# A change to a kernel

A Trainium2 kernel in raw Bass. Each change is traced through the code before it is run; then its result is given, and at the end why.

## The inputs

From the reference program:

~~~python
kernel_name = 'mk_hybrid_d1_jaxref_r8_7b8462'
~~~

The reference program's inputs, by name, type and shape:

~~~text
L0_attn_a_x: float32 [2, 1024, 128]
L0_attn_a_Wq: float32 [128, 1024]
L0_attn_a_Wkv: float32 [128, 128]
L0_attn_a_Wout: float32 [1024, 128]
L0_attn_a_bout: float32 [128]
L0_attn_a_rel_emb: float32 [32, 16]
L0_attn_b_qkv_w: float32 [128, 384]
L0_attn_b_qkv_b: float32 [384]
L0_attn_b_w1_write: float32 [128, 64]
L0_attn_b_w2_write: float32 [128, 64]
L0_attn_b_w1_read: float32 [128, 64]
L0_attn_b_w2_read: float32 [128, 64]
L0_attn_b_kv_geo_w: float32 [128, 256]
L0_attn_b_out_w: float32 [128, 128]
L0_attn_b_out_b: float32 [128]
L0_attn_b_kv_gate: float32 []
L0_attn_b_mem_scale: float32 [16]
L0_attn_b_decay_logits: float32 [16]
L0_ffn_router_w: float32 [128, 8]
L0_ffn_w1: float32 [8, 128, 512]
L0_ffn_b1: float32 [8, 512]
L0_ffn_w2: float32 [8, 512, 128]
L0_ffn_b2: float32 [8, 128]
~~~

## The kernel

This version passes the check below. Parts that the changes do not touch are left out, as marked.

~~~python
import numpy as np
import concourse.bass as bass
from concourse import mybir
from contextlib import ExitStack
F32 = mybir.dt.float32
F32R = mybir.dt.float32r
BF16 = mybir.dt.bfloat16
I32 = mybir.dt.int32
ALU = mybir.AluOpType
ACT = mybir.ActivationFunctionType
AX = mybir.AxisListType
P = 128
BATCH, SEQ, D = 2, 1024, 128
TOK = BATCH * SEQ
TILES = TOK // P
QT = SEQ // P
BANK = 512
BLK = BANK // P
EPS = 1e-5
MASKED = 1e30
A_HEADS, A_DH = 16, 64
BUCKETS, MAX_DIST = 32, 128
BIAS_W = 2 * P
BIAS_M = P + BIAS_W - 1
B_HEADS, B_DH = 16, 8
GRP = 4
REP = P // (GRP * B_DH)
PAIRS = 21
ROWS = 7 * B_HEADS
E, F, CAP = 8, 512, TOK // 8
FB = F // P
SLOTS = E * CAP
DW = D + 4
class Chain:
    def __init__(self, eng, sem):
        self.eng, self.sem, self.n = eng, sem, 0
    def __call__(self, ins):
        self.n += 1
        ins.then_inc(self.sem, 1)
        self.eng.wait_ge(self.sem, self.n)
class Phase:
    def __init__(self, nc, name):
        self.nc, self.name = nc, name
    def __enter__(self):
        self.ctx, self.used = ExitStack(), []
        return self
    def sem(self, name):
        sem = self.ctx.enter_context(self.nc.semaphore(f"{self.name}_{name}"))
        self.used.append(sem)
        return sem
    def psum(self, name, shape):
        return self.ctx.enter_context(self.nc.psum_tensor(f"{self.name}_{name}", shape, F32))
    def sb(self, name, shape, dt=F32):
        return self.ctx.enter_context(self.nc.sbuf_tensor(f"{self.name}_{name}", shape, dt))
    def block(self):
        return self.ctx.enter_context(self.nc.Block())
    def __exit__(self, *a):
        out = self.ctx.__exit__(*a)
# ... lines 59 to 119 stand in the diff
                act.wait_ge(var_ready, k + 1)
# ... lines 121 to 141 stand in the diff
                link(ins)
                rows = slice(parts[k].start, parts[k].stop)
                nc.vector.tensor_scalar(var[:, rows], mv[:, rows, 1], EPS, None, ALU.add).then_inc(var_ready, 1)
            def inverse(k):
                rows = slice(parts[k].start, parts[k].stop)
                dve.wait_ge(dev_ready, k + 1)
                link(nc.vector.reciprocal(rstd[:, rows], dev[:, rows]))
            def normal(c):
                for i in range(c * BLK, (c + 1) * BLK):
# ... lines 151 to 186 stand in the diff
            link(nc.vector.reciprocal(m5[:, :], m4[:, :]))
# ... lines 188 to 198 stand in the diff
    GROUPS = SETS * QT
    UNITS = GROUPS * HS
    RING, SLOTS_S, RUN = 4, 3, 3
# ... lines 202 to 209 left out
    def place(g):
        n = g // QT
        return n // 2, n % 2
# ... lines 213 to 240 left out
    slot, kinds = {}, []
    for t in TICKS:
        for kind, key in in_turn(*t):
            slot[kind, key] = len(kinds)
            kinds.append((kind, key))
    with Phase(nc, name) as ph:
        score = [ph.psum(f"score{i}", [P, 2 * BANK]) for i in range(2)]
        bank = [ph.psum(f"slot{i}", [P, BANK]) for i in range(SLOTS_S)]
# ... lines 249 to 255 left out
        wide = [ph.sb(f"wide{i}", [P, BANK]) for i in range(2)]
# ... lines 257 to 259 left out
        slot_filled, moved_a, moved_b = ph.sem("slot_filled"), ph.sem("moved_a"), ph.sem("moved_b")
        copied, high_done, queries_ready = ph.sem("copied"), ph.sem("high_done"), ph.sem("queries_ready")
        inverted, widened, spread = (ph.sem(n) for n in ("inverted", "widened", "spread"))
        summed, scaled, added = (ph.sem(n) for n in ("summed", "scaled", "added"))
        block = ph.block()
# ... lines 265 to 279 left out
            def open_slot(u):
                if u >= SLOTS_S:
                    pe.wait_ge(*emptied(u - SLOTS_S))
                return bank[u % SLOTS_S]
# ... lines 284 to 309 left out
            def turn(g, i, half):
                dst = open_slot(slot["ab"[half], (g, i)])
                if i == 0:
                    pe.wait_ge(exp_done, (g + 1) * HS)
                for jj in range(BLK):
                    ins = nc.tensor.transpose(dst[:, jj * P:(jj + 1) * P], probs(g)[:, 2 * jj + half, i * P:(i + 1) * P], ident[:, :])
                ins.then_inc(slot_filled, 1)
# ... lines 317 to 479 left out
        def _(pool):
# ... lines 481 to 488 left out
            def widen(g):
# ... lines 490 to 492 left out
                nc.gpsimd.tensor_copy(wide[g % 2][:, :].rearrange("p (h d) -> p h d", h=HS),
                                      rinv[g % 2][:, :].unsqueeze(2).to_broadcast([P, HS, A_DH])).then_inc(widened, 1)
# ... lines 495 to 497 left out
            for g in range(GROUPS):
# ... lines 499 to 503 left out
                    copies(pool, "weights")
                if g == 2:
# ... lines 506 to 512 stand in the diff
    T_STEPS = tuple((c, kt) for c in range(SEQ // BANK) for kt in range((c + 1) * HALF))
    PER = len(S_STEPS)
    GROUPS = BATCH * NG
    STEPS = GROUPS * PER
    LAG = 10
    VW = V9.shape[-1]
    RING, SLOTS_S = 4, 3
# ... lines 520 to 535 left out
    chunk_ends = [n for n in range(STEPS) if ends_chunk(n)]
    def turns_max(n):
        m = n + LAG - 1
        return m if 0 <= m < STEPS and half_of(m) is not None else None
    def turns_out(n):
        k = n - 2
        return k if 0 <= k < STEPS and ends_chunk(k) else None
    def s_part(m):
        qt, c = S_STEPS[m % PER]
# ... lines 545 to 559 stand in the diff
        bank = [ph.psum(f"slot{i}", [P, BANK]) for i in range(SLOTS_S)]
        pv = ph.psum("pv", [P, BANK])
# ... lines 562 to 565 left out
        both = ph.sb("both", [P, GRP, HALF])
# ... lines 567 to 569 left out
        slot_filled, slot_free = ph.sem("slot_filled"), ph.sem("slot_free")
        joined, high, max_ready = ph.sem("joined"), ph.sem("high"), ph.sem("max_ready")
# ... lines 572 to 578 stand in the diff
        def tile_of(m):
            return m // PER * QT + S_STEPS[m % PER][0]
        def place(m):
            G = m // PER
            return G // NG, G % NG
        @block.tensor
# ... lines 585 to 592 stand in the diff
                j = tile_of(m)
                if a == 0 and c == 0:
# ... lines 595 to 600 left out
                if second or not is_small(m):
                    ins.then_inc(slot_filled, 1)
# ... lines 603 to 636 left out
            def turn(u, blocks):
                dst = open_slot(u)
                for j in range(HALF):
                    ins = nc.tensor.transpose(dst[:, j * P:(j + 1) * P], blocks[:, j, :], ident[:, :])
                ins.then_inc(slot_filled, 1)
            for n in range(-LAG, STEPS + 3):
# ... lines 643 to 658 left out
                if turns_max(n) is not None:
                    k = turns_max(n)
                    pe.wait_ge(max_ready, halves_before[k] + 1)
                    turn(slot["max", k], cols[k // PER % 2][:, half_of(k) * HALF:(half_of(k) + 1) * HALF, :])
                if turns_out(n) is not None:
# ... lines 664 to 669 stand in the diff
                qt, c, w = s_part(m)
                u = slot["s", m, a]
                dve.wait_ge(slot_filled, u + 1)
# ... lines 673 to 675 left out
                if qt // HALF == c:
                    ins = nc.vector.tensor_tensor_reduce(out=s, in0=s, in1=later[:, BANK - w:], scale=1.0, scalar=3e38,
                                                         op0=ALU.add, op1=ALU.min, accum_out=found)
                    if second or not is_small(m):
                        ins.then_inc(slot_free, 1)
                else:
                    nc.vector.tensor_reduce(found, s, AX.X, ALU.min).then_inc(slot_free, 1)
            def finish_max(m):
# ... lines 684 to 690 stand in the diff
                    dve.wait_ge(joined, G + 1)
                    found = both[:, :, :]
                found = found.rearrange("p a q -> p q a")
                dst = cols[G % 2][:, half * HALF:(half + 1) * HALF, :].rearrange("p q (a r) -> p q a r", a=GRP)
                nc.vector.tensor_scalar(dst[:, :, :, 0].bitcast(F32R), found, -1.0, None, ALU.mult).then_inc(high, 1)
                dve.wait_ge(high, h + 1)
                nc.vector.scalar_tensor_tensor(dst[:, :, :, 1], found, -1.0, dst[:, :, :, 0], ALU.mult, ALU.subtract).then_inc(max_ready, 1)
            def place_shift(k):
                u, half = slot["max", k], half_of(k)
                dve.wait_ge(slot_filled, u + 1)
# ... lines 701 to 705 left out
                dve.sem_inc(slot_free, 1)
            def normalize(k):
# ... lines 708 to 710 left out
                dve.wait_ge(slot_filled, u + 1)
                got = bank[u % SLOTS_S][:, :].rearrange("p (j a r) -> p j a r", j=HALF, a=GRP)
                r = rinv[i % 2]
                nc.vector.reciprocal(r[:, :, :], got[:, :, :, B_DH]).then_inc(inverted, 1)
                dve.wait_ge(inverted, i + 1)
                at = b * QT + c * HALF
# ... lines 717 to 722 stand in the diff
                    for a in range(GRP):
                        row_least(m, a)
                    if half_of(m) is not None:
                        finish_max(m)
                if turns_max(n) is not None:
# ... lines 728 to 733 stand in the diff
                c, kt, lo = t_part(n)
                act.wait_ge(st_done, 2 * n + pair + 1)
# ... lines 736 to 739 left out
            for n in range(0, STEPS + 1):
# ... lines 741 to 743 left out
                if n >= 1 and ends_chunk(n - 1):
                    i = chunks_before[n - 1]
                    act.wait_ge(pv_done, n)
# ... lines 747 to 752 stand in the diff
                b, g = j // QT // NG, j // QT % NG
                at = b * SEQ + j % QT * P
                if j >= RING:
                    last = max(m for m in range((j - RING) // QT * PER, ((j - RING) // QT + 1) * PER) if tile_of(m) == j - RING)
                    pool.wait_ge(slot_filled, slot["s", last, GRP - 1] + 1)
                nc.gpsimd.tensor_tensor(alone[j % RING][:, :, :], QS4[:, g, at:at + P].bitcast(F32).unsqueeze(1).to_broadcast([P, GRP, P]),
                                        hmask.unsqueeze(2).to_broadcast([P, GRP, P]), ALU.mult).then_inc(q_alone, 1)
            made = 0
            for n in range(-LAG, STEPS):
                need = tile_of(min(n + LAG + 1, STEPS - 1)) + 3
                while made < min(need, GROUPS * QT):
# ... lines 764 to 770 stand in the diff
                        pool.wait_ge(exp_done, 2 * n + pair + 1)
# ... lines 772 to 780 stand in the diff
        turned, moved, y_done, summed = ph.sem("turned"), ph.sem("moved"), ph.sem("y_done"), ph.sem("summed")
        block = ph.block()
        @block.tensor
        def _(pe):
            def turn(c):
                for j in range(BLK):
# ... lines 787 to 816 stand in the diff
    ident = col["ident"]
    lo, hi = COLS["bucket"]
    with Phase(nc, "open") as ph:
        stats, mv = ph.sb("stats", [P, TILES, 6]), ph.sb("mv", [P, TILES, 2])
        var, dev, rstd = ph.sb("var", [P, TILES]), ph.sb("dev", [P, TILES]), ph.sb("rstd", [P, TILES])
        g_ps = ph.psum("g", [P, BANK])
        bank = [ph.psum(f"bank{i}", [P, BANK]) for i in range(2)]
# ... lines 824 to 829 left out
        chain, var_ready, dev_ready = ph.sem("chain"), ph.sem("var_ready"), ph.sem("dev_ready")
        xn_ready, turned, copied = ph.sem("xn_ready"), ph.sem("turned"), ph.sem("copied")
# ... lines 832 to 834 left out
        block = ph.block()
# ... lines 836 to 913 left out
            def deviation(b):
                act.wait_ge(var_ready, b + 1)
                nc.scalar.activation(dev[:, tiles(b)], var[:, tiles(b)], ACT.Sqrt).then_inc(dev_ready, 1)
            def copy(c):
                act.wait_ge(turned, c + 1)
                b, at = c // 2, 1 + (c % 2) * BANK
                nc.scalar.activation(xnT[:, b, at:at + BANK], bank[c % 2][:, :], ACT.Copy).then_inc(copied, 1)
# ... lines 921 to 955 left out
            def inverse(b):
                dve.wait_ge(dev_ready, b + 1)
                link(nc.vector.reciprocal(rstd[:, tiles(b)], dev[:, tiles(b)]))
            def normal(c):
                for i in range(c * BLK, (c + 1) * BLK):
                    nc.vector.tensor_scalar(xn[:, i, 0:D], X[:, i, :], mv[:, i, 0:1], rstd[:, i:i + 1],
                                            ALU.subtract, ALU.mult).then_inc(xn_ready, 1)
# ... lines 963 to 988 left out
            nc.vector.tensor_copy(upper_bf[:, :], col["upper"])
            nc.vector.tensor_scalar(xn[:, :, D].bitcast(I32), col["spare"], -1.0, None, ALU.add)
            nc.vector.tensor_copy(ones_bf[:, :], col["ones"])
def experts(nc, name, X, gate, b1T, w1, w2, b2, weights, sent, xe_dram, ye_dram, ident, out):
    with Phase(nc, name) as ph:
        RING = 2
# ... lines 995 to 1002 left out
        turned, xeT_ready, h_done = ph.sem("turned"), ph.sem("xeT_ready"), ph.sem("h_done")
        relu_act, relu_dve, y_done, ye_ready = ph.sem("relu_act"), ph.sem("relu_dve"), ph.sem("y_done"), ph.sem("ye_ready")
# ... lines 1005 to 1008 left out
        block = ph.block()
        @block.gpsimd
        def _(pool):
            for e in range(E):
                pool.wait_ge(ye_ready, e + 1)
                for c in range(2):
                    token = xe[:, 2 * e + c, D:D + 1].bitcast(I32)
                    pool.indirect_dma_start(out=ye_dram[:, :], out_offset=bass.IndirectOffsetOnAxis(ap=token, axis=0),
                                            in_=ye[e % RING][:, c, :], in_offset=None).then_inc(returned[e % RING], 16)
# ... lines 1018 to 1036 left out
            def turn(e):
                pe.wait_ge(xe_ready[e], 16)
                if e >= RING:
                    pe.wait_ge(xeT_ready, e - RING + 1)
                for c in range(2):
                    ins = nc.tensor.transpose(t_ps[e % RING][:, c * P:(c + 1) * P], xe[:, 2 * e + c, 0:D], ident[:, :])
                ins.then_inc(turned, 1)
# ... lines 1044 to 1075 left out
            def copy(e):
                act.wait_ge(turned, e + 1)
                if e >= RING:
                    act.wait_ge(h_done, 2 * (e - RING) + 2)
                nc.scalar.activation(xeT[e % RING][:, :], t_ps[e % RING][:, :], ACT.Copy).then_inc(xeT_ready, 1)
# ... lines 1081 to 1119 left out
def value_blocks(room):
    return room[:, 0:TILES * B_HEADS * 32].rearrange("p (t h d) -> p t h d", t=TILES, h=B_HEADS)
# ... lines 1122 to 1139 left out
        V9 = value_blocks(room)
# ... lines 1141 to 1143 left out
        bank = [ph.psum(f"bank{i}", [P, BANK]) for i in range(NB)]
        acc, flip = ph.psum("acc", [P, BANK]), ph.psum("flip", [P, BATCH, BLK, 64])
        g_done, g_moved, chain = ph.sem("g_done"), ph.sem("g_moved"), ph.sem("chain")
        lines, squared, made = ph.sem("lines"), ph.sem("squared"), ph.sem("made")
        read_ready = ph.sem("read_ready")
        turned, used = ph.sem("turned"), ph.sem("used")
        summed, inverted, scaled_read = ph.sem("summed"), ph.sem("inverted"), ph.sem("scaled_read")
        scored, s_moved, flipped = ph.sem("scored"), ph.sem("s_moved"), ph.sem("flipped")
        nz, ez, dec_exp = ph.sem("nz"), ph.sem("ez"), ph.sem("dec_exp")
        mv = ph.sb("mv", [P, TILES, 2])
        var, dev, rstd = ph.sb("var", [P, TILES]), ph.sb("dev", [P, TILES]), ph.sb("rstd", [P, TILES])
        var_ready, dev_ready = ph.sem("var_ready"), ph.sem("dev_ready")
        xn_ready, x_turned, copied = ph.sem("xn_ready"), ph.sem("x_turned"), ph.sem("copied")
        turns = [acc[:, :], flip[:, :, :, :].rearrange("p b j k -> p (b j k)")]
        NC = TILES // BLK
        zeroed, shifted, q_done, q_ready = ph.sem("zeroed"), ph.sem("shifted"), ph.sem("q_done"), ph.sem("q_ready")
        NG, NK = H // GRP, 3
# ... lines 1161 to 1175 left out
        block = ph.block()
# ... lines 1177 to 1316 left out
            def deviation(b):
                tiles = slice(b * QT, (b + 1) * QT)
                act.wait_ge(var_ready, b + 1)
                nc.scalar.activation(dev[:, tiles], var[:, tiles], ACT.Sqrt).then_inc(dev_ready, 1)
            def copy(c):
                act.wait_ge(x_turned, c + 1)
                b, at = c // 2, 1 + (c % 2) * BANK
                nc.scalar.activation(xnT[:, b, at:at + BANK], turns[c % 2], ACT.Copy).then_inc(copied, 1)
# ... lines 1325 to 1403 left out
            def variance(b):
                for i in range(b * QT, (b + 1) * QT):
                    ins = nc.vector.bn_aggr(mv[:, i, :], stats[:, i, :])
                link(ins)
                tiles = slice(b * QT, (b + 1) * QT)
                nc.vector.tensor_scalar(var[:, tiles], mv[:, tiles, 1], EPS, None, ALU.add).then_inc(var_ready, 1)
            def inverse(b):
                tiles = slice(b * QT, (b + 1) * QT)
                dve.wait_ge(dev_ready, b + 1)
                link(nc.vector.reciprocal(rstd[:, tiles], dev[:, tiles]))
            def normal(c):
                for i in range(c * BLK, (c + 1) * BLK):
                    nc.vector.tensor_scalar(xn[:, i, 0:D], X[:, i, :], mv[:, i, 0:1], rstd[:, i:i + 1],
                                            ALU.subtract, ALU.mult).then_inc(xn_ready, 1)
# ... lines 1418 to 1567 left out
COLS, at = {}, 0
# ... lines 1569 to 1583 left out
    put("prio", np.tile(E - np.arange(E), (P, TILES)))
# ... lines 1585 to 1593 left out
    copy = (r // B_DH) % REP
# ... lines 1595 to 1603 left out
        half = BUCKETS // 2
# ... lines 1605 to 1611 left out
def build(nc, t, out):
    ctx = ExitStack()
    with ctx:
        def sb(name, shape, dt=F32):
            return ctx.enter_context(nc.sbuf_tensor(name, shape, dt))
        def dram(name, shape):
            return nc.dram_tensor(name, shape, F32, kind="Internal")
        X, xn, xnT = sb("X", [P, TILES, D]), sb("xn", [P, TILES, DW]), sb("xnT", [P, BATCH, SEQ + 1])
        tab = sb("tab", [P, TABLE_W])
        col = {k: tab[:, lo:hi] for k, (lo, hi) in COLS.items()}
        ident = col["ident"]
        upper_bf, ones_bf = sb("upper_bf", [P, P], BF16), sb("ones_bf", [P, P], BF16)
        wkv = sb("wkv", [P, 2, 2, A_DH])
        woa, bouta = sb("woa", [P, A_HEADS * A_DH // P, D]), sb("bouta", [P, D])
        router, b1T = sb("router", [P, E]), sb("b1T", [P, FB, E])
# ... lines 1627 to 1629 left out
        wob, boutb = sb("wob", [P, 1, D]), sb("boutb", [P, D])
        kv_gate, scale_row, decay = sb("kv_gate", [P, 1]), sb("scale_row", [P, B_HEADS]), sb("decay", [P, 1])
        slot, gate = sb("slot", [P, TILES], I32), sb("gate", [P, TILES])
        stats = sb("stats", [P, TILES, 6])
        bias_dram = dram("bias_by_query_and_key", [A_HEADS * P, BIAS_W])
        by_dist_dram = dram("bias_by_distance", [B_HEADS, BIAS_M])
        xe_dram, ye_dram = ([dram(f"{n}{k}", [SLOTS + TOK, w]) for k in range(2)] for n, w in (("to_experts", DW), ("from_experts", D)))
        def row(a, n, offset=0):
# ... lines 1638 to 1643 left out
        ph = attn.enter_context(Phase(nc, "setup"))
# ... lines 1645 to 1714 left out
                pool.wait_ge(cleared, 8)
        raw_0 = attn.enter_context(nc.sbuf_tensor("raw_0", [P, BANK], F32))
# ... lines 1717 to 1723 stand in the diff
                def loads(block):
                    @block.sync
                    def _(sp):
                        for e in range(E):
# ... lines 1728 to 1741 stand in the diff
            later = a.enter_context(nc.sbuf_tensor("later", [P, BANK], F32))
            cols = [a.enter_context(nc.sbuf_tensor(f"cols{i}", [P, QT, P], F32)) for i in range(2)]
            QS4 = a.enter_context(nc.sbuf_tensor("QS4", [P, B_HEADS // GRP, TOK], F32R))
            with nc.sbuf_tensor("q_rest", [P, B_HEADS // GRP, TOK], F32) as q_rest:
                pass
            KS4 = a.enter_context(nc.sbuf_tensor("KS4", [P, B_HEADS // GRP, TOK], F32R))
            room = a.enter_context(nc.sbuf_tensor("room", [P, 2 * TILES * PAIRS * B_HEADS], F32))
# ... lines 1749 to 1754 left out
            geometry(nc, X, stats, xn, xnT, geow[:, :], col["sel"].rearrange("p (g h) -> p g h", g=3), decay, scale_row, kv_gate, gate_b, ident,
# ... lines 1756 to 1768 stand in the diff
                sp.wait_ge(stored, 16 * (TILES // BLK))
# ... lines 1770 to 1786 left out
~~~

## The check

Each version is built for the chip and then run in the instruction-level simulator with its race detector on. The run must end, and the outputs must be finite and agree with the reference within bounds. A version can fail by a data race, a semaphore race, a deadlock, NaN or inf, wrong values, a read of memory that it has not written, or a refusal by the build. The simulator fills memory that was never written with NaN and refuses most reads of bytes that still belong to an earlier tile.

## Change 1, to the kernel above

~~~diff
--- before.py
+++ after.py
@@ -59,61 +59,84 @@
         for sem in self.used:
             self.nc.sync.sem_clear(sem)
         return out
-def dispatch(nc, name, X, stats, xn, xnT, ident, router, consts, slot, gate, xe_dram, sent, loads):
-    upper, ones_bf, prio, spare_e, spare = consts
+class Routing:
+    def __init__(self, room, consts, slot):
+        self.upper, self.ones_bf, self.prio, self.spare_e, self.spare = consts
+        self.slot = slot
+        TE = TILES * E
+        self.rank, self.best, self.mask, self.kept, self.row = (room[:, i * TE:(i + 1) * TE].rearrange("p (t e) -> p t e", e=E) for i in range(5))
+        at = 5 * TE
+        self.mask_bf = room[:, at:at + TE // 2].bitcast(BF16).rearrange("p (t e) -> p t e", e=E)
+        at += TE // 2
+        self.var, self.rstd, self.m1, self.m2, self.found = (room[:, at + i * TILES:at + (i + 1) * TILES] for i in range(5))
+        at += 5 * TILES
+        self.mv = room[:, at:at + 2 * TILES].rearrange("p (t k) -> p t k", k=2)
+def chunk(x, c):
+    return x[:, c * BLK:(c + 1) * BLK]
+def wide(x):
+    return x.unsqueeze(2).to_broadcast([P, BLK, E])
+def count_places(nc, route, c, out):
+    nc.tensor.matmul(out, route.upper[:, :], chunk(route.mask_bf, c), start=True, stop=False)
+    for i in range(c * BLK):
+        nc.tensor.matmul(out, route.ones_bf[:, :], route.mask_bf[:, i:i + 1, :].to_broadcast([P, BLK, E]), start=False, stop=False)
+    for s in range(1, BLK):
+        ins = nc.tensor.matmul(out[:, s:BLK, :], route.ones_bf[:, :], route.mask_bf[:, c * BLK:(c + 1) * BLK - s, :], start=False, stop=s == BLK - 1)
+    return ins
+def dispatch(nc, name, X, stats, xn, xnT, ident, router, route, first, gate, xe_dram, sent, loads):
     NC = TILES // BLK
+    CHUNKS = range(first, NC)
     with Phase(nc, name) as ph:
-        mv = ph.sb("mv", [P, TILES, 2])
-        var, dev, rstd = ph.sb("var", [P, TILES]), ph.sb("dev", [P, TILES]), ph.sb("rstd", [P, TILES])
-        rank, best, ex = (ph.sb(n, [P, TILES, E]) for n in ("rank", "best", "ex"))
-        mask, mask_bf = ph.sb("mask", [P, TILES, E]), ph.sb("mask_bf", [P, TILES, E], BF16)
-        kept, row = ph.sb("kept", [P, TILES, E]), ph.sb("row", [P, TILES, E])
-        m1, m2, m3, m4, m5, found = (ph.sb(n, [P, TILES]) for n in ("m1", "m2", "m3", "m4", "m5", "found"))
+        mv, var, rstd, rank, best, mask, mask_bf = route.mv, route.var, route.rstd, route.rank, route.best, route.mask, route.mask_bf
+        kept, row, m1, m2, found, slot = route.kept, route.row, route.m1, route.m2, route.found, route.slot
+        dev, ex = ph.sb("dev", [P, TILES]), ph.sb("ex", [P, TILES, E])
+        m3, m4, m5 = (ph.sb(n, [P, TILES]) for n in ("m3", "m4", "m5"))
         bank = [ph.psum(f"bank{i}", [P, BANK]) for i in range(NC)]
-        logit = ph.psum("logit", [P, BANK // E, E])
+        logit = [ph.psum(f"logit{i}", [P, BANK // E, E]) for i in range(2)]
         count = [ph.psum(f"count{i}", [P, BANK // E, E]) for i in range(2)]
         chain, var_ready, dev_ready = ph.sem("chain"), ph.sem("var_ready"), ph.sem("dev_ready")
         xn_ready, turned, copied, routed = ph.sem("xn_ready"), ph.sem("turned"), ph.sem("copied"), ph.sem("routed")
         masked, counted, placed, ranked, exped = (ph.sem(n) for n in ("masked", "counted", "placed", "ranked", "exped"))
         block = ph.block()
         loads(block)
-        parts = (range(0, 2 * BLK), range(2 * BLK, TILES))
-        def chunk(x, c):
-            return x[:, c * BLK:(c + 1) * BLK]
+        parts = (range(0, 2 * BLK), range(2 * BLK, TILES)) if first == 0 else tuple(range(c * BLK, (c + 1) * BLK) for c in CHUNKS)
+        def nth(c):
+            return c - first + 1
         @block.tensor
         def _(pe):
             def turn(c):
                 for j in range(BLK):
                     i = c * BLK + j
-                    pe.wait_ge(xn_ready, i + 1)
+                    pe.wait_ge(xn_ready, i - first * BLK + 1)
                     ins = nc.tensor.transpose(bank[c][:, j * P:(j + 1) * P], xn[:, i, 0:D], ident[:, :])
                 ins.then_inc(turned, 1)
             def logits(c):
-                pe.wait_ge(copied, c + 1)
+                pe.wait_ge(copied, nth(c))
                 for i in range(c * BLK, (c + 1) * BLK):
                     at = 1 + (i % QT) * P
-                    ins = nc.tensor.matmul(logit[:, i, :], xnT[:, i // QT, at:at + P], router[:, :], start=True, stop=True)
+                    ins = nc.tensor.matmul(logit[c % 2][:, i, :], xnT[:, i // QT, at:at + P], router[:, :], start=True, stop=True)
                 ins.then_inc(routed, 1)
             def counts(c):
-                out = count[c % 2]
-                pe.wait_ge(masked, c + 1)
-                if c >= 2:
-                    pe.wait_ge(placed, c - 1)
-                nc.tensor.matmul(out[:, 0:BLK, :], upper[:, :], chunk(mask_bf, c), start=True, stop=False)
-                for i in range(c * BLK):
-                    nc.tensor.matmul(out[:, 0:BLK, :], ones_bf[:, :], mask_bf[:, i:i + 1, :].to_broadcast([P, BLK, E]), start=False, stop=False)
-                for s in range(1, BLK):
-                    ins = nc.tensor.matmul(out[:, s:BLK, :], ones_bf[:, :], mask_bf[:, c * BLK:(c + 1) * BLK - s, :], start=False, stop=s == BLK - 1)
-                ins.then_inc(counted, 1)
-            turn(0)
-            logits(0)
-            counts(0)
-            turn(1)
-            for c in range(1, NC):
-                logits(c)
-                if c + 1 < NC:
-                    turn(c + 1)
-                counts(c)
+                pe.wait_ge(masked, nth(c))
+                if c >= first + 2:
+                    pe.wait_ge(placed, nth(c) - 2)
+                count_places(nc, route, c, count[c % 2][:, 0:BLK, :]).then_inc(counted, 1)
+            if first == 0:
+                turn(0)
+                logits(0)
+                counts(0)
+                turn(1)
+                for c in range(1, NC):
+                    logits(c)
+                    if c + 1 < NC:
+                        turn(c + 1)
+                    counts(c)
+            else:
+                for c in CHUNKS:
+                    turn(c)
+                for c in CHUNKS:
+                    logits(c)
+                for c in CHUNKS:
+                    counts(c)
         @block.scalar
         def _(act):
             def deviation(k):
@@ -121,21 +144,22 @@
                 rows = slice(parts[k].start, parts[k].stop)
                 nc.scalar.activation(dev[:, rows], var[:, rows], ACT.Sqrt).then_inc(dev_ready, 1)
             def copy(c):
-                act.wait_ge(turned, c + 1)
+                act.wait_ge(turned, nth(c))
                 b, at = c // (QT // BLK), 1 + (c % (QT // BLK)) * BANK
                 nc.scalar.activation(xnT[:, b, at:at + BANK], bank[c][:, :], ACT.Copy).then_inc(copied, 1)
             deviation(0)
-            copy(0)
-            deviation(1)
-            for c in range(1, NC):
+            if first:
+                deviation(1)
+            copy(first)
+            if not first:
+                deviation(1)
+            for c in CHUNKS[1:]:
                 copy(c)
-            act.wait_ge(ranked, NC)
+            act.wait_ge(ranked, len(CHUNKS))
             nc.scalar.activation(ex[:, :, :], rank[:, :, :], ACT.Exp).then_inc(exped, 1)
         @block.vector
         def _(dve):
             link = Chain(dve, chain)
-            def wide(x):
-                return x.unsqueeze(2).to_broadcast([P, BLK, E])
             def variance(k):
                 for i in parts[k]:
                     ins = nc.vector.bn_aggr(mv[:, i, :], stats[:, i, :])
@@ -151,36 +175,46 @@
                     nc.vector.tensor_scalar(xn[:, i, 0:D], X[:, i, :], mv[:, i, 0:1], rstd[:, i:i + 1],
                                             ALU.subtract, ALU.mult).then_inc(xn_ready, 1)
             def choose(c):
-                dve.wait_ge(routed, c + 1)
-                link(nc.vector.tensor_reduce(chunk(m1, c), chunk(logit, c), AX.X, ALU.max))
-                nc.vector.tensor_tensor(chunk(rank, c), chunk(logit, c), wide(chunk(m1, c)), ALU.subtract).then_inc(ranked, 1)
-                dve.wait_ge(ranked, c + 1)
-                link(nc.vector.scalar_tensor_tensor(chunk(best, c), chunk(rank, c), 0.0, chunk(prio, c), ALU.is_equal, ALU.mult))
+                dve.wait_ge(routed, nth(c))
+                link(nc.vector.tensor_reduce(chunk(m1, c), chunk(logit[c % 2], c), AX.X, ALU.max))
+                nc.vector.tensor_tensor(chunk(rank, c), chunk(logit[c % 2], c), wide(chunk(m1, c)), ALU.subtract).then_inc(ranked, 1)
+                dve.wait_ge(ranked, nth(c))
+                link(nc.vector.scalar_tensor_tensor(chunk(best, c), chunk(rank, c), 0.0, chunk(route.prio, c), ALU.is_equal, ALU.mult))
                 link(nc.vector.tensor_reduce(chunk(m2, c), chunk(best, c), AX.X, ALU.max))
                 nc.vector.tensor_tensor(chunk(mask_bf, c), chunk(best, c), wide(chunk(m2, c)), ALU.is_equal).then_inc(masked, 1)
                 link(nc.vector.tensor_tensor(chunk(mask, c), chunk(best, c), wide(chunk(m2, c)), ALU.is_equal))
             def place(c):
                 here = count[c % 2][:, 0:BLK, :]
-                dve.wait_ge(counted, c + 1)
+                dve.wait_ge(counted, nth(c))
                 nc.vector.scalar_tensor_tensor(chunk(kept, c), here, float(CAP), chunk(mask, c), ALU.is_le, ALU.mult)
-                link(nc.vector.tensor_tensor(chunk(row, c), here, chunk(spare_e, c), ALU.subtract))
+                link(nc.vector.tensor_tensor(chunk(row, c), here, chunk(route.spare_e, c), ALU.subtract))
                 link(nc.vector.tensor_tensor(chunk(row, c), chunk(row, c), chunk(kept, c), ALU.mult))
                 link(nc.vector.tensor_reduce(chunk(found, c), chunk(row, c), AX.X, ALU.add))
-                nc.vector.scalar_tensor_tensor(chunk(slot, c), chunk(found, c), -1.0, chunk(spare, c), ALU.add, ALU.add).then_inc(placed, 1)
+                nc.vector.scalar_tensor_tensor(chunk(slot, c), chunk(found, c), -1.0, chunk(route.spare, c), ALU.add, ALU.add).then_inc(placed, 1)
             variance(0)
-            nc.vector.tensor_scalar(xn[:, :, D].bitcast(I32), spare[:, :], -(SLOTS + 1.0), None, ALU.add)
-            inverse(0)
-            normal(0)
-            variance(1)
-            normal(1)
-            inverse(1)
-            choose(0)
-            place(0)
-            normal(2)
-            normal(3)
-            for c in range(1, NC):
-                choose(c)
-                place(c)
+            if first == 0:
+                nc.vector.tensor_scalar(xn[:, :, D].bitcast(I32), route.spare[:, :], -(SLOTS + 1.0), None, ALU.add)
+                inverse(0)
+                normal(0)
+                variance(1)
+                normal(1)
+                inverse(1)
+                choose(0)
+                place(0)
+                normal(2)
+                normal(3)
+                for c in range(1, NC):
+                    choose(c)
+                    place(c)
+            else:
+                variance(1)
+                inverse(0)
+                normal(first)
+                inverse(1)
+                normal(first + 1)
+                for c in CHUNKS:
+                    choose(c)
+                    place(c)
             dve.wait_ge(exped, 1)
             nc.vector.tensor_reduce(m3[:, :], ex[:, :, :], AX.X, ALU.max)
             link(nc.vector.tensor_reduce(m4[:, :], ex[:, :, :], AX.X, ALU.add))
@@ -188,11 +222,15 @@
             nc.vector.tensor_tensor(gate[:, :], m3[:, :], m5[:, :], ALU.mult)
         @block.gpsimd
         def _(pool):
-            for i in range(TILES):
-                if i % BLK == 0:
-                    pool.wait_ge(placed, i // BLK + 1)
-                pool.indirect_dma_start(out=xe_dram[:, :], out_offset=bass.IndirectOffsetOnAxis(ap=slot[:, i:i + 1], axis=0),
-                                        in_=xn[:, i, :], in_offset=None).then_inc(sent, 16)
+            if first:
+                send_tiles(nc, range(BLK, first * BLK), route, xn, xe_dram, sent)
+            for c in CHUNKS:
+                pool.wait_ge(placed, nth(c))
+                send_tiles(nc, range(c * BLK, (c + 1) * BLK), route, xn, xe_dram, sent)
+def send_tiles(nc, tiles, route, xn, xe_dram, sent):
+    for i in tiles:
+        nc.gpsimd.indirect_dma_start(out=xe_dram[:, :], out_offset=bass.IndirectOffsetOnAxis(ap=route.slot[:, i:i + 1], axis=0),
+                                     in_=xn[:, i, :], in_offset=None).then_inc(sent, 16)
 def attention_a(nc, name, xnT, wq, KH, KL, Vd, bias_near, woa, X, stats, ident, raw_0, QS_0, bias_loaded, biased, copies, beside):
     HS = 8
     SETS = BATCH * A_HEADS // HS
@@ -506,7 +544,7 @@
                     copies(pool, "bias", 1)
                 if g == 3:
                     copies(pool, "lines")
-def attention_b(nc, name, QS4, KS4, V9, O_all, ident, hmask, ones_r, later, cols, bias_out):
+def attention_b(nc, name, QS4, KS4, V9, O_all, ident, hmask, ones_r, later, cols, bias_out, X, stats, w_out, xn, xnT, router, route):
     NG = B_HEADS // GRP
     HALF = BANK // P
     S_STEPS = tuple((qt, c) for qt in range(QT) for c in range(1 + qt // HALF))
@@ -545,15 +583,20 @@
         return qt, c, min(BANK, P * (qt + 1) - c * BANK)
     def is_small(m):
         return s_part(m)[2] <= BANK // 2
-    slot, opened = {}, 0
+    END = STEPS - LAG
+    BESIDE = {END: (("ot", 0),), END + 1: (("y", 0), ("ot", 1)), END + 2: (("y", 1),), END + 5: (("xt", 0),),
+              END + 6: (("xt", 1), ("logit", 0)), END + 7: (("count", 0), ("logit", 1)), END + 8: (("count", 1),)}
+    slot, opened, by_other = {}, 0, {}
     for n in range(-LAG, STEPS + 3):
         if n + LAG < STEPS:
             for a in range(GRP):
                 slot["s", n + LAG, a] = opened
                 opened += a % 2 or not is_small(n + LAG)
-        for kind, k in (("max", turns_max(n)), ("out", turns_out(n))):
+        for kind, k in (("max", turns_max(n)), ("out", turns_out(n))) + BESIDE.get(n, ()):
             if k is not None:
                 slot[kind, k] = opened
+                if kind not in ("max", "out"):
+                    by_other[opened] = (kind, k)
                 opened += 1
     with Phase(nc, name) as ph:
         st = ph.psum("st", [P, GRP, BANK])
@@ -572,7 +615,19 @@
         shift_ready = ph.sem("shift_ready")
         st_done, exp_done, masked = ph.sem("st_done"), ph.sem("exp_done"), ph.sem("masked")
         pv_done, out_ready, inverted = ph.sem("pv_done"), ph.sem("out_ready"), ph.sem("inverted")
+        oT = [xnT[:, 1, 1 + i * BANK:1 + (i + 1) * BANK] for i in range(2)]
+        half, slope = ph.sb("half", [P, QT]), ph.sb("slope", [P, QT])
+        x_biased, oT_ready, summed, var_ready, guessed = (ph.sem(n) for n in ("x_biased", "oT_ready", "summed", "var_ready", "guessed"))
+        xn_ready, xnT_ready, ranked, marked, placed, chain = (ph.sem(n) for n in ("xn_ready", "xnT_ready", "ranked", "marked", "placed", "chain"))
+        freed_by = {"ot": oT_ready, "y": summed, "xt": xnT_ready, "logit": ranked, "count": placed}
         block = ph.block()
+        def own_frees(u):
+            return u + 1 - sum(v <= u for v in by_other)
+        def emptied(u):
+            if u in by_other:
+                kind, c = by_other[u]
+                return freed_by[kind], c + 1
+            return slot_free, own_frees(u)
         def t_part(n):
             c, kt = T_STEPS[n % PER]
             return c, kt, max(0, kt * P - c * BANK)
@@ -585,8 +640,33 @@
         def _(pe):
             def open_slot(u):
                 if u >= SLOTS_S:
-                    pe.wait_ge(slot_free, u - SLOTS_S + 1)
+                    pe.wait_ge(*emptied(u - SLOTS_S))
                 return bank[u % SLOTS_S]
+            def turn_out(c):
+                if c == 0:
+                    pe.wait_ge(*emptied(slot["out", chunk_ends[2 * NG - 1]]))
+                turn(slot["ot", c], O_all[:, c * BLK:(c + 1) * BLK, :])
+            def project(c):
+                dst = open_slot(slot["y", c])
+                pe.wait_ge(oT_ready, c + 1)
+                for j in range(BLK):
+                    ins = nc.tensor.matmul(dst[:, j * P:(j + 1) * P], oT[c][:, j * P:(j + 1) * P], w_out[:, :], start=True, stop=True)
+                ins.then_inc(slot_filled, 1)
+            def turn_normal(c):
+                pe.wait_ge(xn_ready, c + 1)
+                turn(slot["xt", c], xn[:, c * BLK:(c + 1) * BLK, 0:D])
+            def logits(c):
+                dst = open_slot(slot["logit", c])
+                pe.wait_ge(xnT_ready, c + 1)
+                for j in range(BLK):
+                    at = 1 + c * BANK + j * P
+                    ins = nc.tensor.matmul(dst[:, j * E:(j + 1) * E], xnT[:, 0, at:at + P], router[:, :], start=True, stop=True)
+                ins.then_inc(slot_filled, 1)
+            def counts(c):
+                dst = open_slot(slot["count", c])
+                pe.wait_ge(marked, c + 1)
+                count_places(nc, route, c, dst[:, 0:BLK * E].rearrange("p (t e) -> p t e", e=E)).then_inc(slot_filled, 1)
+            beside = {"ot": turn_out, "y": project, "xt": turn_normal, "logit": logits, "count": counts}
             def scores(m, a):
                 b, g = place(m)
                 qt, c, w = s_part(m)
@@ -664,6 +744,8 @@
                     k = turns_out(n)
                     pe.wait_ge(out_ready, chunks_before[k] + 1)
                     turn(slot["out", k], OT[chunks_before[k] % 2][:, :].rearrange("p (j q) -> p j q", j=HALF))
+                for kind, c in BESIDE.get(n, ()):
+                    beside[kind](c)
         @block.vector
         def _(dve):
             def row_least(m, a):
@@ -684,7 +766,7 @@
                 half = half_of(m)
                 G = m // PER
                 h = halves_before[m]
-                dve.wait_ge(slot_free, slot["s", m, GRP - 1] + 1)
+                dve.wait_ge(*emptied(slot["s", m, GRP - 1]))
                 found = least[G % 2][:, 0, :, half * HALF:(half + 1) * HALF]
                 if half:
                     nc.vector.tensor_tensor(both[:, :, :], found, least[G % 2][:, 1, :, HALF:], ALU.min).then_inc(joined, 1)
@@ -717,6 +799,57 @@
                 dst = O_all[:, at:at + HALF, g * GRP * B_DH:(g + 1) * GRP * B_DH].rearrange("p j (a d) -> p j a d", a=GRP)
                 nc.vector.tensor_tensor(dst, got[:, :, :, 0:B_DH], r[:, :, :].unsqueeze(3).to_broadcast([P, HALF, GRP, B_DH]),
                                         ALU.mult).then_inc(slot_free, 1)
+            link = Chain(dve, chain)
+            def add_out(c):
+                u = slot["y", c]
+                dve.wait_ge(slot_filled, u + 1)
+                dve.wait_ge(x_biased, 1)
+                x = X[:, c * BLK:(c + 1) * BLK, :]
+                nc.vector.tensor_tensor(x, x, bank[u % SLOTS_S][:, :].rearrange("p (j d) -> p j d", j=BLK), ALU.add).then_inc(summed, 1)
+                dve.wait_ge(summed, c + 1)
+                for i in range(c * BLK, (c + 1) * BLK):
+                    ins = nc.vector.bn_stats(stats[:, i, :], X[:, i, :])
+                link(ins)
+            def variance():
+                for i in range(QT):
+                    ins = nc.vector.bn_aggr(route.mv[:, i, :], stats[:, i, :])
+                link(ins)
+                nc.vector.memset(half[:, :], -0.5)
+                nc.vector.tensor_scalar(route.var[:, 0:QT], route.mv[:, 0:QT, 1], EPS, None, ALU.add).then_inc(var_ready, 1)
+            def inverse():
+                r = route.rstd[:, 0:QT]
+                dve.wait_ge(guessed, 1)
+                for _ in range(2):
+                    link(nc.vector.tensor_tensor(slope[:, :], r, route.var[:, 0:QT], ALU.mult))
+                    link(nc.vector.scalar_tensor_tensor(slope[:, :], slope[:, :], -0.5, r, ALU.mult, ALU.mult))
+                    link(nc.vector.scalar_tensor_tensor(r, slope[:, :], 1.5, r, ALU.add, ALU.mult))
+            def normal(c):
+                for i in range(c * BLK, (c + 1) * BLK):
+                    ins = nc.vector.tensor_scalar(xn[:, i, 0:D], X[:, i, :], route.mv[:, i, 0:1], route.rstd[:, i:i + 1], ALU.subtract, ALU.mult)
+                ins.then_inc(xn_ready, 1)
+            def choose(c):
+                u = slot["logit", c]
+                got = bank[u % SLOTS_S][:, 0:BLK * E].rearrange("p (t e) -> p t e", e=E)
+                rank, best = chunk(route.rank, c), chunk(route.best, c)
+                dve.wait_ge(slot_filled, u + 1)
+                link(nc.vector.tensor_reduce(chunk(route.m1, c), got, AX.X, ALU.max))
+                nc.vector.tensor_tensor(rank, got, wide(chunk(route.m1, c)), ALU.subtract).then_inc(ranked, 1)
+                dve.wait_ge(ranked, c + 1)
+                link(nc.vector.scalar_tensor_tensor(best, rank, 0.0, chunk(route.prio, c), ALU.is_equal, ALU.mult))
+                link(nc.vector.tensor_reduce(chunk(route.m2, c), best, AX.X, ALU.max))
+                nc.vector.tensor_tensor(chunk(route.mask_bf, c), best, wide(chunk(route.m2, c)), ALU.is_equal).then_inc(marked, 1)
+                link(nc.vector.tensor_tensor(chunk(route.mask, c), best, wide(chunk(route.m2, c)), ALU.is_equal))
+            def place_tokens(c):
+                u = slot["count", c]
+                got = bank[u % SLOTS_S][:, 0:BLK * E].rearrange("p (t e) -> p t e", e=E)
+                kept, row = chunk(route.kept, c), chunk(route.row, c)
+                dve.wait_ge(slot_filled, u + 1)
+                nc.vector.scalar_tensor_tensor(kept, got, float(CAP), chunk(route.mask, c), ALU.is_le, ALU.mult)
+                link(nc.vector.tensor_tensor(row, got, chunk(route.spare_e, c), ALU.subtract))
+                link(nc.vector.tensor_tensor(row, row, kept, ALU.mult))
+                link(nc.vector.tensor_reduce(chunk(route.found, c), row, AX.X, ALU.add))
+                nc.vector.scalar_tensor_tensor(chunk(route.slot, c), chunk(route.found, c), -1.0, chunk(route.spare, c), ALU.add, ALU.add
+                                               ).then_inc(placed, 1)
             for n in range(-LAG, STEPS + 3):
                 m = n + LAG
                 if m < STEPS:
@@ -728,6 +861,18 @@
                     place_shift(turns_max(n))
                 if turns_out(n) is not None:
                     normalize(turns_out(n))
+                for kind, c in BESIDE.get(n, ()):
+                    if kind == "y":
+                        add_out(c)
+                        if c == 1:
+                            variance()
+                            inverse()
+                            normal(0)
+                            normal(1)
+                    if kind == "logit":
+                        choose(c)
+                    if kind == "count":
+                        place_tokens(c)
         @block.scalar
         def _(act):
             def exp(n, pair):
@@ -747,6 +892,12 @@
                     if i >= 2:
                         act.wait_ge(slot_filled, slot["out", chunk_ends[i - 2]] + 1)
                     nc.scalar.activation(OT[i % 2][:, :], pv[:, :], ACT.Copy).then_inc(out_ready, 1)
+                for kind, c in BESIDE.get(n, ()):
+                    if kind in ("ot", "xt"):
+                        u = slot[kind, c]
+                        act.wait_ge(slot_filled, u + 1)
+                        dst = oT[c][:, :] if kind == "ot" else xnT[:, 0, 1 + c * BANK:1 + (c + 1) * BANK]
+                        nc.scalar.activation(dst, bank[u % SLOTS_S][:, :], ACT.Copy).then_inc(freed_by[kind], 1)
         @block.gpsimd
         def _(pool):
             def query_alone(j):
@@ -764,7 +915,10 @@
                     query_alone(made)
                     made += 1
                 if n in (0, PER):
-                    bias_out(n // PER)
+                    bias_out(n // PER).then_inc(x_biased, 1)
+                if n == END + 3:
+                    pool.wait_ge(var_ready, 1)
+                    nc.gpsimd.tensor_tensor(route.rstd[:, 0:QT], route.var[:, 0:QT], half[:, :], ALU.pow).then_inc(guessed, 1)
                 if n >= 0 and on_diagonal(n):
                     c, kt, lo = t_part(n)
                     for pair in range(2):
@@ -772,9 +926,10 @@
                         part = probT[n % 2][:, 2 * pair:2 * pair + 2, lo:lo + P]
                         nc.gpsimd.affine_select(part, part, [[0, 2], [1, P]], ALU.is_ge, 0.0, base=0,
                                                 channel_multiplier=-1).then_inc(masked, 1)
-def project_out(nc, name, O_all, w_out, X, stats, ident):
+def project_out(nc, name, O_all, w_out, X, stats, ident, first, route, xn, xe_dram, sent):
     with Phase(nc, name) as ph:
         NC = TILES // BLK
+        CHUNKS = range(first, NC)
         pt = [ph.psum(f"pt{i}", [P, BANK]) for i in range(NC)]
         y_ps = [ph.psum(f"y{i}", [P, BLK, P]) for i in range(NC)]
         oT = [ph.sb(f"oT{i}", [P, BANK]) for i in range(NC)]
@@ -787,30 +942,31 @@
                     ins = nc.tensor.transpose(pt[c][:, j * P:(j + 1) * P], O_all[:, c * BLK + j, :], ident[:, :])
                 ins.then_inc(turned, 1)
             def project(c):
-                pe.wait_ge(moved, c + 1)
+                pe.wait_ge(moved, c - first + 1)
                 for j in range(BLK):
                     ins = nc.tensor.matmul(y_ps[c][:, j, :], oT[c][:, j * P:(j + 1) * P], w_out[:, :], start=True, stop=True)
                 ins.then_inc(y_done, 1)
-            turn(0)
-            turn(1)
-            for c in range(NC):
+            for c in CHUNKS:
+                turn(c)
+            for c in CHUNKS:
                 project(c)
-                if c + 2 < NC:
-                    turn(c + 2)
         @block.scalar
         def _(act):
-            for c in range(NC):
-                act.wait_ge(turned, c + 1)
+            for c in CHUNKS:
+                act.wait_ge(turned, c - first + 1)
                 nc.scalar.activation(oT[c][:, :], pt[c][:, :], ACT.Copy).then_inc(moved, 1)
         @block.vector
         def _(dve):
-            for c in range(NC):
+            for c in CHUNKS:
                 tiles = slice(c * BLK, (c + 1) * BLK)
-                dve.wait_ge(y_done, c + 1)
+                dve.wait_ge(y_done, c - first + 1)
                 nc.vector.tensor_tensor(X[:, tiles, :], X[:, tiles, :], y_ps[c][:, :, :], ALU.add).then_inc(summed, 1)
-                dve.wait_ge(summed, c + 1)
+                dve.wait_ge(summed, c - first + 1)
                 for i in range(c * BLK, (c + 1) * BLK):
                     nc.vector.bn_stats(stats[:, i, :], X[:, i, :])
+        @block.gpsimd
+        def _(pool):
+            send_tiles(nc, range(0, BLK), route, xn, xe_dram, sent)
 def opening(nc, t, X, xn, xnT, tab, col, wkv, rel, g_sb, by_dist_dram, bias_near, upper_bf, ones_bf, KH, KL, Vd, wqa, raw, QS,
             wq_loaded, expand, expanded, load_bias):
     NC = TILES // BLK
@@ -1717,7 +1873,9 @@
         QS_0 = [attn.enter_context(nc.sbuf_tensor(f"QS_0{c}", [P, BLK, P], F32R)) for c in "ab"]
         opening(nc, t, X, xn, xnT, tab, col, wkv, rel, g_sb, by_dist_dram, bias_near, upper_bf, ones_bf, KH, KL, Vd, wqa, raw_0, QS_0,
                 wq_loaded, expand, expanded, load_bias)
-        def moe(name, k, store=None):
+        consts = (upper_bf, ones_bf) + tuple(col[k].rearrange("p (t e) -> p t e", t=TILES) for k in ("prio", "spare_e")) + (col["spare"],)
+        route = Routing(woa[:, :, :].rearrange("p j d -> p (j d)"), consts, slot)
+        def moe(name, k, sent, first, store=None):
             with Phase(nc, name + "_weights") as w:
                 w1, w2, b2 = w.sb("w1", [P, E, F]), w.sb("w2", [P, E, FB, D]), w.sb("b2", [P, E, D])
                 weights = [w.sem(f"expert{e}") for e in range(E)]
@@ -1728,14 +1886,13 @@
                             sp.dma_start(w1[:, e, :], t["w1"][e]).then_inc(weights[e], 16)
                             sp.dma_start(w2[:, e, :, :], t["w2"][e].rearrange("(f p) d -> p f d", p=P)).then_inc(weights[e], 16)
                             sp.dma_start(b2[:, e, :], row(t["b2"], D, e * D)).then_inc(weights[e], 16)
-                sent = w.sem("sent")
-                dispatch(nc, name + "_ln", X, stats, xn, xnT, ident, router,
-                         (upper_bf, ones_bf) + tuple(col[k].rearrange("p (t e) -> p t e", t=TILES) for k in ("prio", "spare_e")) + (col["spare"],),
-                         slot, gate, xe_dram[k], sent, loads)
+                dispatch(nc, name + "_ln", X, stats, xn, xnT, ident, router, route, first, gate, xe_dram[k], sent, loads)
                 experts(nc, name + "_experts", X, gate, b1T, w1, w2, b2, weights, sent, xe_dram[k], ye_dram[k], ident, store)
         with attn:
             attention_a(nc, "attn_a", xnT, wqa, KH, KL, Vd, bias_near, woa, X, stats, ident, raw_0, QS_0, bias_loaded, biased, copies, last_loads)
-        moe("moe1", 0)
+        routing = ctx.enter_context(Phase(nc, "routing"))
+        sent = [routing.sem(f"sent{k}") for k in range(2)]
+        moe("moe1", 0, sent[0], 0)
         with ExitStack() as a:
             gate_b = a.enter_context(nc.sbuf_tensor("gate_b", [P, TILES, B_HEADS], F32))
             ones_r = a.enter_context(nc.sbuf_tensor("ones_r", [P, P], F32R))
@@ -1756,13 +1913,14 @@
                      constants, w_q, q_bias, col["qscale"], QS4, w_kv, k_bias, v_bias, wob[:, 0, :], boutb[:, :], q_rest, KS4, room)
             def bias_out(b):
                 mine = X[:, b * QT:(b + 1) * QT, :]
-                nc.gpsimd.tensor_tensor(mine, mine, boutb[:, :].unsqueeze(1).to_broadcast([P, QT, D]), ALU.add)
+                return nc.gpsimd.tensor_tensor(mine, mine, boutb[:, :].unsqueeze(1).to_broadcast([P, QT, D]), ALU.add)
             O = a.enter_context(nc.sbuf_tensor("Ob", [P, TILES, D], F32))
-            attention_b(nc, "attn_b", QS4, KS4, value_blocks(room), O, ident, col["hmask"], ones_r, later, cols, bias_out)
-            project_out(nc, "out_b", O, wob[:, 0, :], X, stats, ident)
+            attention_b(nc, "attn_b", QS4, KS4, value_blocks(room), O, ident, col["hmask"], ones_r, later, cols, bias_out,
+                        X, stats, wob[:, 0, :], xn, xnT, router, route)
+            project_out(nc, "out_b", O, wob[:, 0, :], X, stats, ident, QT // BLK, route, xn, xe_dram[1], sent[1])
         with Phase(nc, "store") as ph:
             stored = ph.sem("stored")
-            moe("moe2", 1, (out, stored))
+            moe("moe2", 1, sent[1], QT // BLK, (out, stored))
             block = ph.block()
             @block.sync
             def _(sp):
~~~

### Trace

1. Hunks in order.
- `Routing` places rank, best, mask, kept, row, mask_bf, var, rstd, m1, m2, found and mv in one SBUF room. `chunk`, `wide` and `count_places` become module functions.
- `dispatch` takes `route` and `first`, uses two `logit` banks, rebases its waits with `nth`, and moves the sends into `send_tiles`.
- `attention_b` gains the `BESIDE` slots, `by_other`, `emptied`, new semaphores, `half`, `slope`, and work on all four engines. It writes X, stats, xn, xnT and route for tiles 0 to 7.
- `project_out` handles chunks 2 and 3 and sends tiles 0 to 3.
- `build` puts `route` in `woa`, adds a `routing` phase with two `sent` semaphores, and runs moe2 with `first` = 2.

2. Does the room fit in `woa`? It has 8*128 = 1024 floats. TE = 128, so five tensors take 640, mask_bf takes 64, five vectors of 16 take 80, and mv takes 32. The sum is 816. `woa` is last an operand in `attention_a`, and the first route write comes in moe1. The fit holds.

3. PSUM in `dispatch`: 4 `bank`, 2 `logit` (64*8*4 = 2048 B each) and 2 `count` give 8 banks, exactly full. `attention_b` keeps st 4, slots 3 and pv 1. `project_out` keeps 4 + 4.

4. `dispatch` with first = 2. `turn(2)` waits `xn_ready` 8-8+1 = 1, and the last tile waits 8; `normal(2)` and `normal(3)` give 8. `copy(2)` waits `turned` 1, `logits(2)` waits `copied` 1, `counts(3)` waits `masked` 2. The `placed` wait needs c >= 4 and never runs; banks 0 and 1 are each used once. ACT runs deviation(0), deviation(1), copy(2), copy(3), while DVE runs variance(0), variance(1) before any inverse, so no cycle forms. ACT waits `ranked` 2 and then reads all 16 tiles of rank; 0 to 7 come from `attention_b`.

5. `dispatch` with first = 0. `logits(2)` reuses logit bank 0 after `counts(1)` waited `masked` 2, and that follows choose(0)'s reads. `counts(2)` waits `placed` 1, the old number. The rest keeps its counts.

6. Slot schedule. PER = 12, STEPS = 96, END = 86. With m = n+10, the last s slots open at n = 85, followed by out(83). At 86: max(95), ot0. At 87: y0, ot1. At 88: y1. At 89: out(87). At 91: xt0. At 92: xt1, logit0. At 93: count0, logit1. At 94: count1. At 97: out(95). PE runs max, then out, then `BESIDE`, as the numbering does, and each opened slot gets one `slot_filled`, so u+1 stays right.

7. Is `slot_free` still counted correctly? Only s, max and out increment it. `own_frees(u)` subtracts foreign slots up to u. For out(87), the five foreign slots ot0, y0, ot1, y1 and none later need care: that is four, so the threshold is u+1-4, which normalize(87) produces. Foreign slots use c+1 on their own semaphore, incremented once per c. `finish_max` is moved to `emptied` also.

8. Reuse, three slots back. ot0 needs the last s; y0 needs out(83); ot1 needs max(95); y1 needs ot0 (`oT_ready` 1); out(87) needs y0 (`summed` 1); xt0 needs ot1; xt1 needs y1; logit0 needs out(87); count0 needs xt0; logit1 needs xt1; count1 needs logit0 (`ranked` 1); out(95) needs count0 (`placed` 1). Each release has its producer in an earlier step or earlier in DVE order. `ranked` comes after both reads of the logit bank, and `placed` after both reads of the count bank.

9. Can DVE's wait on `guessed` close a cycle? At n = 88 DVE waits for Pool's n = 89. Pool must first finish its masks up to 88, which need `exp_done` from ACT. ACT at 88 needs `pv_done` 88 and the slot fills through ot1, all PE work. PE meets its first new wait on DVE's normal work at 91, with `xn_ready` 1; out(87) at 89 needs `summed` 1, done at n = 87. Pool waits `var_ready` 1, incremented before DVE blocks. The exact position of the score and value matmuls in PE's loop is left out; `turns_out(n)` = n-2 is consistent with them being ahead of this. No cycle shows.

10. PE and ACT at the tail. PE at 92 waits `xnT_ready` 1 for logit0; ACT gives it at n = 91. PE at 93 waits `marked` 1 from choose(0), run by DVE at 92, and `xnT_ready` 2 from ACT at 92. ACT's loop reaches 96 and DVE's 98, so every entry of `BESIDE` is visited.

11. Data for ot0: O_all tiles 0 to 3 for all four head groups. The wait is on slot out of `chunk_ends[7]` = step 47, normalized at n = 49. This covers all of batch 0. `oT` lies in xnT batch 1, and the later dispatch rewrites that half in `copy(2)` and `copy(3)` before its logits read it.

12. X: `bias_out(0)` increments `x_biased` at n = 0 and `bias_out(1)` at n = 12. `add_out` waits for 1 and touches tiles 0 to 7 only; bias_out(1) writes 8 to 15. bn_stats follows a `summed` wait, bn_aggr follows a link. wob was handed to `geometry` before; its load wait lies in omitted lines.

13. Inverse root: Pool computes var^(-0.5) through `ALU.pow` on fp32 SBUF operands. `half` is memset on DVE before the instruction that increments `var_ready`, and the DVE queue is strict FIFO in the Trainium skill's ScalarE/VectorE queue account. Two Newton passes compute (1.5 - 0.5*var*r*r)*r, each op linked. The algebra is right. The Trainium skill does not say whether the op is accepted on this engine; no PSUM operand is involved.

14. Does the new `half` tensor collide with local names? `finish_max` and `place_shift` assign their own local `half`, while `variance` and the Pool line read the outer one. `slot` is a dict here, and tokens go to `route.slot`. `marked` is distinct from the mask semaphore.

15. Sends for moe2. Tiles 0 to 3 go in `project_out`, 4 to 7 at the start of `dispatch`, 8 to 15 after `placed` 1 and 2: sixteen DMAs, 256 on `sent[1]`, as before. xn tiles 0 to 7 are not written after `attention_b`; `normal(2)` and `normal(3)` write 8 to 15. The token column D, written in moe1, is not rewritten, and the printed geometry writes only 0:D. `sent` is owned by the outer phase, so no clear falls between the sends and the wait.

16. counts in `attention_b`: `count_places` starts with start=True over all [P,4,8] and then accumulates, c = 1 including tiles 0 to 3. By the Trainium skill's PSUM page the first matmul clears the whole bank's bits; no other group is open in that bank. `counts(2)` in dispatch reads mask_bf 0 to 7 from the persistent room. Cumulative places match.

17. Weighing: no ordering or counting fault appears. The riskiest new access is the reuse of the three slots by foreign owners, closed by `pe.wait_ge(*emptied(u - SLOTS_S))`. What remains is acceptance of pow and unseen lines. The forecast is a pass.

Verdict before the run: it passes the check (chance of passing: 82 in 100).

### Result

The version passed the check.

## Why change 1 passed

A near version failed with a data race:

~~~text
PsumBankConflict: PSUM bank conflict (core 0): DVE READ(moe2_ln_logit) and the earlier PE WRITE(moe2_ln_logit) both use PSUM bank 4, partitions 0-31, and nothing orders them: the earlier instruction is PE instruction #4814 and engine DVE is only synchronized with PE instructions through #4810.
Prior Instruction I-14623 :  PE Matmult out=[dt.float32@moe2_ln_logit_set+120:[[512, 128], [1, 8]]] in=[dt.float32@router_set:[[8, 128], [1, 8]], dt.float32@xnT_set+1922:[[2050, 128], [1, 128]]] start_tensor_calc=True stop_tensor_calc=True tile_size=(128, 128) tile_position=(0, 0)  update:S[moe2_ln_routed]++1
[cut]
~~~

From that version to this one:

~~~diff
--- before.py
+++ after.py
@@ -92,5 +92,5 @@
         m3, m4, m5 = (ph.sb(n, [P, TILES]) for n in ("m3", "m4", "m5"))
         bank = [ph.psum(f"bank{i}", [P, BANK]) for i in range(NC)]
-        logit = ph.psum("logit", [P, BANK // E, E])
+        logit = [ph.psum(f"logit{i}", [P, BANK // E, E]) for i in range(2)]
         count = [ph.psum(f"count{i}", [P, BANK // E, E]) for i in range(2)]
         chain, var_ready, dev_ready = ph.sem("chain"), ph.sem("var_ready"), ph.sem("dev_ready")
@@ -114,5 +114,5 @@
                 for i in range(c * BLK, (c + 1) * BLK):
                     at = 1 + (i % QT) * P
-                    ins = nc.tensor.matmul(logit[:, i, :], xnT[:, i // QT, at:at + P], router[:, :], start=True, stop=True)
+                    ins = nc.tensor.matmul(logit[c % 2][:, i, :], xnT[:, i // QT, at:at + P], router[:, :], start=True, stop=True)
                 ins.then_inc(routed, 1)
             def counts(c):
@@ -177,6 +177,6 @@
             def choose(c):
                 dve.wait_ge(routed, nth(c))
-                link(nc.vector.tensor_reduce(chunk(m1, c), chunk(logit, c), AX.X, ALU.max))
-                nc.vector.tensor_tensor(chunk(rank, c), chunk(logit, c), wide(chunk(m1, c)), ALU.subtract).then_inc(ranked, 1)
+                link(nc.vector.tensor_reduce(chunk(m1, c), chunk(logit[c % 2], c), AX.X, ALU.max))
+                nc.vector.tensor_tensor(chunk(rank, c), chunk(logit[c % 2], c), wide(chunk(m1, c)), ALU.subtract).then_inc(ranked, 1)
                 dve.wait_ge(ranked, nth(c))
                 link(nc.vector.scalar_tensor_tensor(chunk(best, c), chunk(rank, c), 0.0, chunk(route.prio, c), ALU.is_equal, ALU.mult))
~~~

With `first` = 2 the tensor queue issues both `logits` groups back to back: `for c in CHUNKS: logits(c)`. Each waits only `pe.wait_ge(copied, nth(c))`, which ScalarE raises, so nothing holds `logits(3)` until the Vector engine has read chunk 2's logits. `choose(2)` waits `routed` 1, which `logits(2)` supplies, and may read while `logits(3)` writes.

The near version kept both groups in one tensor, `logit = ph.psum("logit", ...)`. Its message names a DVE read of `moe2_ln_logit` against a PE write of it in PSUM bank 4. The write printed has offset 120 = 15*8, which is tile 15, the last matmul of `logits(3)`, and it carries the `routed` increment. The reader is likely an operation of `choose(2)`, which has waited only for the earlier increment. Different columns do not help: the message judges by bank and partitions, and the Trainium skill's PSUM page also guards by bank and quadrant.

Here `logit[c % 2]` puts chunk 2 in `logit0` and chunk 3 in `logit1`, each a full 2048-byte bank, and each is written once in this branch. `choose(3)` waits `routed` 2. With `first` = 0, `counts(c)` waits `masked` before the next `logits`, so each earlier chunk's reads are over.

On a chip. No chip run of this version is shown, and a pass in the simulator leaves that open.

The trace in hindsight. The forecast was right, but the deciding place got little. Step 3 only counts the `logit` banks and step 5 checks their reuse for `first` = 0; step 4 traces `first` = 2 without asking whether `choose(2)` can read while `logits(3)` writes. Step 17 names the three-slot ring as the riskiest access instead.

Step 7 is false only in the words "the five foreign slots": the foreign slots up to out(87) are ot0, y0, ot1 and y1, four, as the step itself then says. Its threshold u+1-4 and "normalize(87) produces" hold, since `turns_out(n)` is n-2 and the slot opened at n = 89 is out(87).

The pass settles step 13's doubt about `ALU.pow` for this check. Steps 9 and 12 rested on left-out lines.

To carry over. When a change drops a consumer's wait from between two matmul groups on the tensor queue, check whether the groups share a PSUM bank with a reader on another engine, even at disjoint columns.
